# A change to a kernel

A Trainium2 kernel in Tile for eight cores. Each change is traced through the code before it is run; then its result is given, and at the end why.

## The inputs

From the reference program:

~~~python
kernel_name = 'mk_audio_tower_d1_tok_audfeat1024_r4_880198'
~~~

The reference program's inputs, by name, type and shape, before any split over the cores:

~~~text
x: bfloat16 [8, 750, 256]
L0_tok_conv_w: bfloat16 [256, 256, 2]
L0_tok_conv_b: bfloat16 [256]
L0_tok_ln_gamma: bfloat16 [256]
L0_tok_ln_beta: bfloat16 [256]
L0_attn_W_qkv: bfloat16 [256, 3072]
L0_attn_W_out: bfloat16 [1024, 256]
L0_ffn_router_w: bfloat16 [256, 8]
L0_ffn_router_b: bfloat16 [8]
L0_ffn_w1: bfloat16 [8, 256, 2048]
L0_ffn_b1: bfloat16 [8, 2048]
L0_ffn_w2: bfloat16 [8, 1024, 256]
L0_ffn_b2: bfloat16 [8, 256]
~~~

## The kernel

This version passes the check below.

~~~python
from contextlib import ExitStack
import concourse.bass as bass
from concourse import mybir
from concourse.kernels.custom_comms.mesh import tile_mesh_allgather_device
BF = mybir.dt.bfloat16
F32 = mybir.dt.float32
ALU = mybir.AluOpType
ACT = mybir.ActivationFunctionType
AX = mybir.AxisListType
P = 125
NT = 3
T = 375
NE = 8
CAP = 128
EPS = 1e-5
def input_shard_spec():
    return {"x": (("core_a", "core_b", "hbm"), None, None)}
def kernel(tc, ins, outs):
    nc = tc.nc
    out = outs[0]
    x = ins["x"]
    with (
        tc.sbuf_pool(name="const", bufs=1) as cp,
        tc.sbuf_pool(name="work", bufs=2) as wp,
        tc.psum_pool(name="psb", bufs=2) as pb,
        tc.psum_pool(name="psm", bufs=4) as pm,
    ):
        es = ExitStack()
        ap_ = es.enter_context(tc.sbuf_pool(name="early", bufs=1))
        def mm_tile(shape, dtype=F32):
            return pm.tile(shape, dtype, name="mm", tag="mm")
        x_sb = ap_.tile([P, NT, 512], BF, name="x_sb")
        nc.sync.dma_start(
            out=x_sb[:], in_=x[0, :, :].flatten().rearrange("(c p f) -> p c f", c=NT, p=P)
        )
        cw_sb = ap_.tile([128, 2, 512], BF, name="cw_sb")
        nc.scalar.dma_start(
            out=cw_sb[:],
            in_=ins["L0_tok_conv_w"][:, :, :].flatten().rearrange("(c p f) -> p c f", c=2, p=128),
        )
        rows = cp.tile([1, 784], BF, name="rows")
        nc.scalar.dma_start(out=rows[0:1, 0:256], in_=ins["L0_tok_ln_gamma"][None, :])
        nc.scalar.dma_start(out=rows[0:1, 256:512], in_=ins["L0_tok_ln_beta"][None, :])
        nc.scalar.dma_start(out=rows[0:1, 512:520], in_=ins["L0_ffn_router_b"][None, :])
        nc.scalar.dma_start(out=rows[0:1, 520:776], in_=ins["L0_tok_conv_b"][None, :])
        wqkv = ap_.tile([128, 2, 3072], BF, name="wqkv")
        nc.sync.dma_start(out=wqkv[:], in_=ins["L0_attn_W_qkv"].rearrange("(k p) f -> p k f", p=128))
        wout = cp.tile([128, 8, 256], BF, name="wout")
        nc.sync.dma_start(out=wout[:], in_=ins["L0_attn_W_out"].rearrange("(k p) f -> p k f", p=128))
        rw = cp.tile([128, 2, 8], BF, name="rw")
        nc.sync.dma_start(out=rw[:], in_=ins["L0_ffn_router_w"].rearrange("(k p) f -> p k f", p=128))
        b1s = cp.tile([128, 2048], BF, name="b1s")
        nc.gpsimd.memset(b1s[:], 0.0)
        nc.sync.dma_start(out=b1s[0:8, :], in_=ins["L0_ffn_b1"][:, :])
        b2s = cp.tile([8, 256], BF, name="b2s")
        nc.sync.dma_start(out=b2s[:], in_=ins["L0_ffn_b2"][:, :])
        w1 = cp.tile([128, NE, 2, 2048], BF, name="w1")
        w2 = cp.tile([128, NE, 8, 256], BF, name="w2")
        for e in range(NE):
            nc.sync.dma_start(
                out=w1[:, e, :, :], in_=ins["L0_ffn_w1"][e, :, :].rearrange("(k p) f -> p k f", p=128)
            )
            nc.sync.dma_start(
                out=w2[:, e, :, :], in_=ins["L0_ffn_w2"][e, :, :].rearrange("(k p) f -> p k f", p=128)
            )
        onesf = cp.tile([128, 128], BF, name="onesf")
        nc.vector.memset(onesf[:], 1.0)
        ident = cp.tile([128, 128], BF, name="ident")
        nc.gpsimd.affine_select(
            out=ident[:], in_=onesf[:], pattern=[[-1, 128]], compare_op=ALU.is_equal, fill=0.0, base=0,
            channel_multiplier=1,
        )
        half = cp.tile([128, 128], BF, name="half")
        nc.vector.tensor_scalar(out=half[:], in0=ident[:], scalar1=0.5, scalar2=None, op0=ALU.mult)
        ut = cp.tile([128, 128], BF, name="ut")
        nc.gpsimd.affine_select(
            out=ut[:], in_=onesf[:], pattern=[[1, 128]], compare_op=ALU.is_gt, fill=0.0, base=0,
            channel_multiplier=-1,
        )
        iota = cp.tile([128, NE * CAP], F32, name="iota")
        nc.gpsimd.iota(iota[:], pattern=[[1, NE * CAP]], base=0, channel_multiplier=0,
                       allow_small_or_imprecise_dtypes=True)
        ie = cp.tile([128, NE], F32, name="ie")
        nc.gpsimd.iota(ie[:], pattern=[[1, NE]], base=0, channel_multiplier=0,
                       allow_small_or_imprecise_dtypes=True)
        iem8 = cp.tile([128, NE], F32, name="iem8")
        nc.vector.tensor_scalar(out=iem8[:], in0=ie[:], scalar1=-8.0, scalar2=None, op0=ALU.add)
        sel = cp.tile([128, NE, CAP], BF, name="sel")
        nc.vector.memset(sel[:], 1.0)
        nc.gpsimd.affine_select(
            out=sel[:], in_=sel[:], pattern=[[-1, NE], [0, CAP]], compare_op=ALU.is_equal, fill=0.0,
            base=0, channel_multiplier=1,
        )
        neghalf = cp.tile([128, NT], F32, name="neghalf")
        nc.vector.memset(neghalf[:], -0.5)
        gb = cp.tile([128, 520], F32, name="gb")
        g_ps = mm_tile([128, 512])
        nc.tensor.matmul(g_ps[:], lhsT=onesf[0:1, :], rhs=rows[0:1, 0:512], start=True, stop=True)
        nc.scalar.copy(gb[:, 0:512], g_ps[:])
        g_ps2 = mm_tile([128, 8])
        nc.tensor.matmul(g_ps2[:], lhsT=onesf[0:1, :], rhs=rows[0:1, 512:520], start=True, stop=True)
        nc.scalar.copy(gb[:, 512:520], g_ps2[:])
        cwt = ap_.tile([128, 2, 2, 256], BF, name="cwt")
        cwv = cw_sb[:].rearrange("p c (i k) -> p c k i", k=2)
        for k in range(2):
            tp = mm_tile([128, 2, 256], BF)
            for ih in range(2):
                for oc in range(2):
                    nc.tensor.transpose(
                        tp[:, ih, oc * 128:(oc + 1) * 128], cwv[:, oc, k, ih * 128:(ih + 1) * 128], ident[:]
                    )
            nc.scalar.copy(cwt[:, k, :, :], tp[:])
        xt = ap_.tile([128, NT, 4, P], BF, name="xt")
        for c in range(NT):
            tp = mm_tile([128, 4, 128], BF)
            for q in range(4):
                nc.tensor.transpose(tp[:, q, 0:P], x_sb[:, c, q * 128:(q + 1) * 128], ident[0:P, 0:P])
            nc.vector.tensor_copy(xt[:, c, :, :], tp[:, :, 0:P])
        def layernorm_stats(src, c):
            st = wp.tile([P, nc.vector.BN_STATS_DIM], F32, name="st")
            nc.vector.bn_stats(out=st[:], in_=src)
            mv = wp.tile([P, nc.vector.BN_AGGR_DIM], F32, name="mv")
            nc.vector.bn_aggr(out=mv[:], in_=st[:])
            ve = wp.tile([P, 1], F32, name="ve")
            nc.vector.tensor_scalar(out=ve[:], in0=mv[:, 1:2], scalar1=EPS, scalar2=None, op0=ALU.add)
            rstd = wp.tile([P, 1], F32, name="rstd")
            nc.gpsimd.tensor_tensor(out=rstd[:], in0=ve[:], in1=neghalf[0:P, 0:1], op=ALU.pow)
            return mv, rstd
        h = cp.tile([P, NT, 256], F32, name="h")
        n1 = ap_.tile([P, NT, 256], BF, name="n1")
        nT = ap_.tile([128, 2, T], BF, name="nT")
        for c in range(NT):
            ps = mm_tile([P, 256])
            nc.tensor.matmul(ps[:], lhsT=onesf[0:1, 0:P], rhs=rows[0:1, 520:776], start=True, stop=False)
            for k in range(2):
                for ih in range(2):
                    q = k * 2 + ih
                    nc.tensor.matmul(ps[:, ih * 128:(ih + 1) * 128], lhsT=xt[:, c, q, :], rhs=half[:],
                                     start=False, stop=False, skip_group_check=True)
                    nc.tensor.matmul(ps[:], lhsT=xt[:, c, q, :], rhs=cwt[:, k, ih, :], start=False, stop=(q == 3),
                                     skip_group_check=(q != 3))
            mv, rstd = layernorm_stats(ps[:], c)
            t1 = wp.tile([P, 256], F32, name="t1")
            nc.vector.tensor_scalar(out=t1[:], in0=ps[:], scalar1=mv[:, 0:1], scalar2=rstd[:],
                                    op0=ALU.subtract, op1=ALU.mult)
            nc.vector.tensor_tensor(out=t1[:], in0=t1[:], in1=gb[0:P, 0:256], op=ALU.mult)
            nc.vector.tensor_tensor(out=h[:, c, :], in0=t1[:], in1=gb[0:P, 256:512], op=ALU.add)
            mv2, rstd2 = layernorm_stats(h[:, c, :], c)
            nc.vector.tensor_scalar(out=n1[:, c, :], in0=h[:, c, :], scalar1=mv2[:, 0:1], scalar2=rstd2[:],
                                    op0=ALU.subtract, op1=ALU.mult)
            tp = mm_tile([128, 2, 128], BF)
            for k in range(2):
                nc.tensor.transpose(tp[:, k, 0:P], n1[:, c, k * 128:(k + 1) * 128], ident[0:P, 0:P])
            nc.scalar.copy(nT[:, :, c * P:(c + 1) * P], tp[:, :, 0:P])
        vaug = ap_.tile([P, NT, 16, 65], BF, name="vaug")
        nc.vector.memset(vaug[:, :, :, 64:65], 1.0)
        qk = ap_.tile([128, 2, 8, T], BF, name="qk")
        def qk_proj(hp):
            for s in range(2):
                ps = mm_tile([128, T])
                for k in range(2):
                    col = s * 1024 + hp * 128
                    nc.tensor.matmul(ps[:], lhsT=wqkv[:, k, col:col + 128], rhs=nT[:, k, :], start=(k == 0),
                                     stop=(k == 1))
                nc.vector.tensor_copy(qk[:, s, hp, :], ps[:])
        def v_proj(c, half_):
            ps = mm_tile([P, 512])
            for k in range(2):
                col = 2048 + half_ * 512
                nc.tensor.matmul(ps[:], lhsT=nT[:, k, c * P:(c + 1) * P], rhs=wqkv[:, k, col:col + 512],
                                 start=(k == 0), stop=(k == 1))
            nc.vector.tensor_copy(vaug[:, c, half_ * 8:(half_ + 1) * 8, 0:64],
                                  ps[:].rearrange("p (h d) -> p h d", d=64))
        O = ap_.tile([P, NT, 1024], BF, name="O")
        OT = ap_.tile([128, 8, T], BF, name="OT")
        OFF = [0, 375, 625]
        def attn_pair(hp):
            pts = []
            for hh in range(2):
                b = hh * 64
                sc = pb.tile([P, 2, 512], F32, name="sc", tag="big")
                for j in range(3):
                    lo, n = j * P, T - j * P
                    dst = sc[:, 0, 0:375] if j == 0 else (sc[:, 1, 0:250] if j == 1 else sc[:, 1, 250:375])
                    nc.tensor.matmul(dst, lhsT=qk[b:b + 64, 1, hp, lo:lo + P], rhs=qk[b:b + 64, 0, hp, lo:T],
                                     start=True, stop=True)
                pt = wp.tile([P, 750], BF, name="pt", bufs=4)
                nc.scalar.activation(out=pt[:].rearrange("p (b f) -> p b f", b=2), in_=sc[:, :, 0:375],
                                     func=ACT.Exp, scale=0.125)
                for j in range(3):
                    blk = pt[:, OFF[j]:OFF[j] + P]
                    nc.gpsimd.affine_select(out=blk, in_=blk, pattern=[[1, P]], compare_op=ALU.is_ge, fill=0.0,
                                            base=0, channel_multiplier=-1)
                pts.append(pt)
            av = mm_tile([P, 2, 3, 65])
            for hh in range(2):
                pt = pts[hh]
                for i in range(3):
                    for j in range(i + 1):
                        o = OFF[j] + (i - j) * P
                        nc.tensor.matmul(av[:, hh, i, :], lhsT=pt[:, o:o + P], rhs=vaug[:, j, hp * 2 + hh, :],
                                         start=(j == 0), stop=(j == i))
            r = wp.tile([P, 2, 3, 1], F32, name="r")
            nc.vector.reciprocal(r[:], av[:, :, :, 64:65])
            nc.vector.tensor_tensor(
                out=O[:, :, hp * 128:(hp + 1) * 128].rearrange("p i (h d) -> p h i d", h=2),
                in0=av[:, :, :, 0:64], in1=r[:].to_broadcast([P, 2, 3, 64]), op=ALU.mult,
            )
            tp = mm_tile([128, 3, 128], BF)
            for i in range(3):
                nc.tensor.transpose(tp[:, i, 0:P], O[:, i, hp * 128:(hp + 1) * 128], ident[0:P, 0:P])
            nc.vector.tensor_copy(OT[:, hp, :].rearrange("p (i t) -> p i t", i=3), tp[:, :, 0:P])
        for c in range(NT):
            v_proj(c, 0)
        qk_proj(0)
        for c in range(NT):
            v_proj(c, 1)
        for hp in range(8):
            if hp < 7:
                qk_proj(hp + 1)
            attn_pair(hp)
        h2 = cp.tile([P, NT, 256], F32, name="h2")
        n2 = cp.tile([P, NT, 256], BF, name="n2")
        n2T = cp.tile([128, 2, T], BF, name="n2T")
        lg = cp.tile([P, NT, NE], F32, name="lg")
        for c in range(NT):
            ps = mm_tile([P, 256])
            for hp in range(8):
                nc.tensor.matmul(ps[:], lhsT=OT[:, hp, c * P:(c + 1) * P], rhs=wout[:, hp, :], start=(hp == 0),
                                 stop=(hp == 7))
            nc.vector.tensor_tensor(out=h2[:, c, :], in0=ps[:], in1=h[:, c, :], op=ALU.add)
            mv, rstd = layernorm_stats(h2[:, c, :], c)
            nc.vector.tensor_scalar(out=n2[:, c, :], in0=h2[:, c, :], scalar1=mv[:, 0:1], scalar2=rstd[:],
                                    op0=ALU.subtract, op1=ALU.mult)
            tp = mm_tile([128, 2, 128], BF)
            for k in range(2):
                nc.tensor.transpose(tp[:, k, 0:P], n2[:, c, k * 128:(k + 1) * 128], ident[0:P, 0:P])
            nc.scalar.copy(n2T[:, :, c * P:(c + 1) * P], tp[:, :, 0:P])
            lp = mm_tile([P, NE])
            for k in range(2):
                nc.tensor.matmul(lp[:], lhsT=n2T[:, k, c * P:(c + 1) * P], rhs=rw[:, k, :], start=(k == 0),
                                 stop=(k == 1))
            nc.vector.tensor_tensor(out=lg[:, c, :], in0=lp[:], in1=gb[0:P, 512:520], op=ALU.add)
        es.close()
        lp_ = tc.sbuf_pool(name="late", bufs=1, reuse_waits="tile")
        lp_ = es.enter_context(lp_)
        mx = cp.tile([P, NT, 1], F32, name="mx")
        nc.vector.tensor_reduce(out=mx[:], in_=lg[:], axis=AX.X, op=ALU.max)
        ge = cp.tile([P, NT, NE], F32, name="ge")
        nc.vector.tensor_tensor(out=ge[:], in0=lg[:], in1=mx[:].to_broadcast([P, NT, NE]), op=ALU.is_ge)
        nc.vector.tensor_tensor(out=ge[:], in0=ge[:], in1=iem8[0:P, None, :].to_broadcast([P, NT, NE]), op=ALU.mult)
        idx = cp.tile([P, NT, 1], F32, name="idx")
        nc.vector.tensor_reduce(out=idx[:], in_=ge[:], axis=AX.X, op=ALU.min)
        oh = cp.tile([P, NT, NE], BF, name="oh")
        nc.vector.tensor_tensor(out=oh[:], in0=iem8[0:P, None, :].to_broadcast([P, NT, NE]),
                                in1=idx[:].to_broadcast([P, NT, NE]), op=ALU.is_equal)
        cum = mm_tile([P, NT, NE])
        for c in range(NT):
            for c2 in range(c + 1):
                nc.tensor.matmul(cum[:, c, :], lhsT=(ut if c2 == c else onesf)[0:P, 0:P], rhs=oh[:, c2, :],
                                 start=(c2 == 0), stop=(c2 == c))
        rk = cp.tile([P, NT, NE], F32, name="rk")
        nc.vector.tensor_tensor(out=rk[:], in0=cum[:], in1=oh[:], op=ALU.mult)
        rank = cp.tile([P, NT, 1], F32, name="rank")
        nc.vector.tensor_reduce(out=rank[:], in_=rk[:], axis=AX.X, op=ALU.add)
        slot = cp.tile([P, NT, 1], F32, name="slot")
        nc.vector.tensor_scalar(out=idx[:], in0=idx[:], scalar1=8.0, scalar2=float(CAP), op0=ALU.add, op1=ALU.mult)
        nc.vector.tensor_tensor(out=slot[:], in0=idx[:], in1=rank[:], op=ALU.add)
        perm = lp_.tile([P, NT, NE * CAP], BF, name="perm")
        for c in range(NT):
            nc.vector.tensor_scalar(out=perm[:, c, :], in0=iota[0:P, :], scalar1=slot[:, c, :], scalar2=None,
                                    op0=ALU.is_equal)
        xg = lp_.tile([128, 2, NE * CAP], BF, name="xg")
        for hf in range(2):
            for k in range(2):
                ps = mm_tile([128, 512])
                for c in range(NT):
                    nc.tensor.matmul(ps[:], lhsT=n2[:, c, k * 128:(k + 1) * 128],
                                     rhs=perm[:, c, hf * 512:(hf + 1) * 512], start=(c == 0), stop=(c == NT - 1))
                nc.scalar.copy(xg[:, k, hf * 512:(hf + 1) * 512], ps[:])
        permT = lp_.tile([128, NE, T], BF, name="permT")
        for c in range(NT):
            tp = mm_tile([128, NE, 128], BF)
            for e in range(NE):
                nc.tensor.transpose(tp[:, e, 0:P], perm[:, c, e * CAP:(e + 1) * CAP], ident[0:P, 0:P])
            nc.vector.tensor_copy(permT[:, :, c * P:(c + 1) * P], tp[:, :, 0:P])
        ohT = lp_.tile([8, NT, P], BF, name="ohT")
        tp = mm_tile([8, NT, 128], BF)
        for c in range(NT):
            nc.tensor.transpose(tp[:, c, 0:P], oh[:, c, :], ident[0:P, 0:P])
        nc.vector.tensor_copy(ohT[:], tp[:, :, 0:P])
        Y = lp_.tile([128, NE, 256], BF, name="Y")
        for e in range(NE):
            z = wp.tile([128, 8, CAP], BF, name="z")
            rhs = [xg[:, k, e * CAP:(e + 1) * CAP] for k in range(2)]
            for hf in range(2):
                hps = pb.tile([128, 2, 4, CAP], F32, name="hps", tag="big")
                for ag in range(2):
                    for m in range(4):
                        col = ag * 1024 + (hf * 4 + m) * 128
                        dst = hps[:, ag, m, :]
                        for k in range(2):
                            nc.tensor.matmul(dst, lhsT=w1[:, e, k, col:col + 128], rhs=rhs[k], start=(k == 0),
                                             stop=False)
                        nc.tensor.matmul(dst, lhsT=b1s[:, col:col + 128], rhs=sel[:, e, :], start=False, stop=True)
                th = wp.tile([128, 4, CAP], F32, name="th")
                nc.scalar.activation(out=th[:], in_=hps[:, 1, :, :], func=ACT.Tanh, scale=0.5)
                nc.vector.scalar_tensor_tensor(out=z[:, hf * 4:(hf + 1) * 4, :], in0=th[:], scalar=1.0,
                                               in1=hps[:, 0, :, :], op0=ALU.add, op1=ALU.mult)
            yps = mm_tile([128, 2, CAP])
            for dh in range(2):
                for m in range(8):
                    nc.tensor.matmul(yps[:, dh, :], lhsT=w2[:, e, m, dh * 128:(dh + 1) * 128], rhs=z[:, m, :],
                                     start=(m == 0), stop=(m == 7))
            yT = wp.tile([128, 2, CAP], BF, name="yT")
            nc.scalar.mul(yT[:], yps[:], 0.5)
            tp = mm_tile([128, 256], BF)
            for dh in range(2):
                nc.tensor.transpose(tp[:, dh * 128:(dh + 1) * 128], yT[:, dh, :], ident[:])
            nc.vector.tensor_copy(Y[:, e, :], tp[:])
        fin = lp_.tile([P, NT, 256], BF, name="fin")
        for c in range(NT):
            ps = mm_tile([P, 256])
            for e in range(NE):
                nc.tensor.matmul(ps[:], lhsT=permT[:, e, c * P:(c + 1) * P], rhs=Y[:, e, :], start=(e == 0),
                                 stop=False)
            nc.tensor.matmul(ps[:], lhsT=ohT[:, c, :], rhs=b2s[:], start=False, stop=True)
            nc.vector.tensor_tensor(out=fin[:, c, :], in0=ps[:], in1=h2[:, c, :], op=ALU.add)
        every = lp_.tile([P, 8, NT * 256], BF, name="every")
        tile_mesh_allgather_device(tc, every[:], fin[:].rearrange("p c d -> p (c d)"), "R p f -> S p R f",
                                   replica_groups=[list(range(8))])
        for r in range(8):
            nc.sync.dma_start(out=out[r, :, :].rearrange("(c p) d -> p c d", p=P),
                              in_=every[:, r, :].rearrange("p (c d) -> p c d", c=NT))
        es.close()
~~~

## The check

Each version is built for the chip and then run in the instruction-level simulator with its race detector on. The run must end, and the outputs must be finite and agree with the reference within bounds. A version can fail by a data race, a semaphore race, a deadlock, NaN or inf, wrong values, a read of memory that it has not written, or a refusal by the build. The simulator fills memory that was never written with NaN and refuses most reads of bytes that still belong to an earlier tile. Tile gives a tile its slot at its first write; tiles of one tag take their slots in the order in which the code first writes them, while other ready work may be reordered; a deadlock over slots is found when the kernel is built.

## Change 1, to the kernel above

~~~diff
--- before.py
+++ after.py
@@ -1,11 +1,14 @@
 from contextlib import ExitStack
 import concourse.bass as bass
 from concourse import mybir
-from concourse.kernels.custom_comms.mesh import tile_mesh_allgather_device
+from concourse.libnrt import PhysicalAddress, get_dma_mask_from_physical, logical_to_physical_core_id
 BF = mybir.dt.bfloat16
 F32 = mybir.dt.float32
+F16 = mybir.dt.float16
+I32 = mybir.dt.int32
 ALU = mybir.AluOpType
 ACT = mybir.ActivationFunctionType
+EngineType = mybir.EngineType
 AX = mybir.AxisListType
 P = 125
 NT = 3
@@ -29,22 +32,25 @@
         ap_ = es.enter_context(tc.sbuf_pool(name="early", bufs=1))
         def mm_tile(shape, dtype=F32):
             return pm.tile(shape, dtype, name="mm", tag="mm")
+        xv = x[0, :, :].flatten().rearrange("(c p f) -> p c f", c=NT, p=P)
         x_sb = ap_.tile([P, NT, 512], BF, name="x_sb")
-        nc.sync.dma_start(
-            out=x_sb[:], in_=x[0, :, :].flatten().rearrange("(c p f) -> p c f", c=NT, p=P)
-        )
+        nc.sync.dma_start(out=x_sb[:, 0, :], in_=xv[:, 0, :])
         cw_sb = ap_.tile([128, 2, 512], BF, name="cw_sb")
         nc.scalar.dma_start(
             out=cw_sb[:],
             in_=ins["L0_tok_conv_w"][:, :, :].flatten().rearrange("(c p f) -> p c f", c=2, p=128),
         )
+        for c in range(1, NT):
+            nc.sync.dma_start(out=x_sb[:, c, :], in_=xv[:, c, :])
         rows = cp.tile([1, 784], BF, name="rows")
+        nc.scalar.dma_start(out=rows[0:1, 520:776], in_=ins["L0_tok_conv_b"][None, :])
         nc.scalar.dma_start(out=rows[0:1, 0:256], in_=ins["L0_tok_ln_gamma"][None, :])
         nc.scalar.dma_start(out=rows[0:1, 256:512], in_=ins["L0_tok_ln_beta"][None, :])
+        wqkv = ap_.tile([128, 2, 3072], BF, name="wqkv")
+        wqv = ins["L0_attn_W_qkv"].rearrange("(k p) f -> p k f", p=128)
+        for s3 in (2, 0, 1):
+            nc.sync.dma_start(out=wqkv[:, :, s3 * 1024:(s3 + 1) * 1024], in_=wqv[:, :, s3 * 1024:(s3 + 1) * 1024])
         nc.scalar.dma_start(out=rows[0:1, 512:520], in_=ins["L0_ffn_router_b"][None, :])
-        nc.scalar.dma_start(out=rows[0:1, 520:776], in_=ins["L0_tok_conv_b"][None, :])
-        wqkv = ap_.tile([128, 2, 3072], BF, name="wqkv")
-        nc.sync.dma_start(out=wqkv[:], in_=ins["L0_attn_W_qkv"].rearrange("(k p) f -> p k f", p=128))
         wout = cp.tile([128, 8, 256], BF, name="wout")
         nc.sync.dma_start(out=wout[:], in_=ins["L0_attn_W_out"].rearrange("(k p) f -> p k f", p=128))
         rw = cp.tile([128, 2, 8], BF, name="rw")
@@ -77,7 +83,7 @@
             out=ut[:], in_=onesf[:], pattern=[[1, 128]], compare_op=ALU.is_gt, fill=0.0, base=0,
             channel_multiplier=-1,
         )
-        iota = cp.tile([128, NE * CAP], F32, name="iota")
+        iota = cp.tile([128, NE * CAP], F16, name="iota")
         nc.gpsimd.iota(iota[:], pattern=[[1, NE * CAP]], base=0, channel_multiplier=0,
                        allow_small_or_imprecise_dtypes=True)
         ie = cp.tile([128, NE], F32, name="ie")
@@ -162,43 +168,41 @@
                     col = s * 1024 + hp * 128
                     nc.tensor.matmul(ps[:], lhsT=wqkv[:, k, col:col + 128], rhs=nT[:, k, :], start=(k == 0),
                                      stop=(k == 1))
-                nc.vector.tensor_copy(qk[:, s, hp, :], ps[:])
+                (nc.scalar.copy if s == 0 else nc.vector.tensor_copy)(qk[:, s, hp, :], ps[:])
         def v_proj(c, half_):
             ps = mm_tile([P, 512])
             for k in range(2):
                 col = 2048 + half_ * 512
                 nc.tensor.matmul(ps[:], lhsT=nT[:, k, c * P:(c + 1) * P], rhs=wqkv[:, k, col:col + 512],
                                  start=(k == 0), stop=(k == 1))
-            nc.vector.tensor_copy(vaug[:, c, half_ * 8:(half_ + 1) * 8, 0:64],
-                                  ps[:].rearrange("p (h d) -> p h d", d=64))
+            (nc.scalar.copy if half_ == 0 else nc.vector.tensor_copy)(
+                vaug[:, c, half_ * 8:(half_ + 1) * 8, 0:64], ps[:].rearrange("p (h d) -> p h d", d=64))
         O = ap_.tile([P, NT, 1024], BF, name="O")
         OT = ap_.tile([128, 8, T], BF, name="OT")
         OFF = [0, 375, 625]
         def attn_pair(hp):
-            pts = []
-            for hh in range(2):
-                b = hh * 64
-                sc = pb.tile([P, 2, 512], F32, name="sc", tag="big")
-                for j in range(3):
-                    lo, n = j * P, T - j * P
+            pt = wp.tile([P, 2, 750], BF, name="pt", bufs=3)
+            scs = [pb.tile([P, 2, 512], F32, name="sc", tag="big") for _ in range(2)]
+            for j in range(3):
+                for hh in range(2):
+                    b, sc = hh * 64, scs[hh]
+                    lo = j * P
                     dst = sc[:, 0, 0:375] if j == 0 else (sc[:, 1, 0:250] if j == 1 else sc[:, 1, 250:375])
                     nc.tensor.matmul(dst, lhsT=qk[b:b + 64, 1, hp, lo:lo + P], rhs=qk[b:b + 64, 0, hp, lo:T],
                                      start=True, stop=True)
-                pt = wp.tile([P, 750], BF, name="pt", bufs=4)
-                nc.scalar.activation(out=pt[:].rearrange("p (b f) -> p b f", b=2), in_=sc[:, :, 0:375],
+            for hh in range(2):
+                nc.scalar.activation(out=pt[:, hh, :].rearrange("p (b f) -> p b f", b=2), in_=scs[hh][:, :, 0:375],
                                      func=ACT.Exp, scale=0.125)
-                for j in range(3):
-                    blk = pt[:, OFF[j]:OFF[j] + P]
-                    nc.gpsimd.affine_select(out=blk, in_=blk, pattern=[[1, P]], compare_op=ALU.is_ge, fill=0.0,
-                                            base=0, channel_multiplier=-1)
-                pts.append(pt)
+            for j in range(3):
+                blk = pt[:, :, OFF[j]:OFF[j] + P]
+                nc.gpsimd.affine_select(out=blk, in_=blk, pattern=[[0, 2], [1, P]], compare_op=ALU.is_ge, fill=0.0,
+                                        base=0, channel_multiplier=-1)
             av = mm_tile([P, 2, 3, 65])
             for hh in range(2):
-                pt = pts[hh]
                 for i in range(3):
                     for j in range(i + 1):
                         o = OFF[j] + (i - j) * P
-                        nc.tensor.matmul(av[:, hh, i, :], lhsT=pt[:, o:o + P], rhs=vaug[:, j, hp * 2 + hh, :],
+                        nc.tensor.matmul(av[:, hh, i, :], lhsT=pt[:, hh, o:o + P], rhs=vaug[:, j, hp * 2 + hh, :],
                                          start=(j == 0), stop=(j == i))
             r = wp.tile([P, 2, 3, 1], F32, name="r")
             nc.vector.reciprocal(r[:], av[:, :, :, 64:65])
@@ -266,6 +270,21 @@
         slot = cp.tile([P, NT, 1], F32, name="slot")
         nc.vector.tensor_scalar(out=idx[:], in0=idx[:], scalar1=8.0, scalar2=float(CAP), op0=ALU.add, op1=ALU.mult)
         nc.vector.tensor_tensor(out=slot[:], in0=idx[:], in1=rank[:], op=ALU.add)
+        cnt = mm_tile([1, NE])
+        for c in range(NT):
+            nc.tensor.matmul(cnt[:], lhsT=onesf[0:P, 0:1], rhs=oh[:, c, :], start=(c == 0), stop=(c == NT - 1))
+        cnt_i = lp_.tile([1, NE], I32, name="cnt_i")
+        nc.vector.tensor_scalar(out=cnt_i[:], in0=cnt[:], scalar1=1.0, scalar2=float(CAP), op0=ALU.max, op1=ALU.min)
+        regs = [nc.tensor.alloc_register(name=f"cnt{e}") for e in range(NE)]
+        one_r = nc.tensor.alloc_register(name="one")
+        nc.tensor.reg_mov(one_r, 1)
+        sreg = [nc.tensor.shape_register(e) for e in range(NE)]
+        for g in range(2):
+            nc.tensor.load(regs[g * 4:(g + 1) * 4], cnt_i[0:1, g * 4:(g + 1) * 4])
+            nc.tensor.move_shape(
+                sreg[g * 4:(g + 1) * 4],
+                [[(one_r, r), (one_r, one_r), (one_r, one_r), (one_r, one_r)] for r in regs[g * 4:(g + 1) * 4]],
+            )
         perm = lp_.tile([P, NT, NE * CAP], BF, name="perm")
         for c in range(NT):
             nc.vector.tensor_scalar(out=perm[:, c, :], in0=iota[0:P, :], scalar1=slot[:, c, :], scalar2=None,
@@ -292,17 +311,18 @@
         Y = lp_.tile([128, NE, 256], BF, name="Y")
         for e in range(NE):
             z = wp.tile([128, 8, CAP], BF, name="z")
-            rhs = [xg[:, k, e * CAP:(e + 1) * CAP] for k in range(2)]
+            dyn = lambda ap: ap.shape_from_register(sreg[e])
+            rhs = [dyn(xg[:, k, e * CAP:(e + 1) * CAP]) for k in range(2)]
             for hf in range(2):
                 hps = pb.tile([128, 2, 4, CAP], F32, name="hps", tag="big")
                 for ag in range(2):
                     for m in range(4):
                         col = ag * 1024 + (hf * 4 + m) * 128
-                        dst = hps[:, ag, m, :]
+                        dst = dyn(hps[:, ag, m, :])
                         for k in range(2):
                             nc.tensor.matmul(dst, lhsT=w1[:, e, k, col:col + 128], rhs=rhs[k], start=(k == 0),
                                              stop=False)
-                        nc.tensor.matmul(dst, lhsT=b1s[:, col:col + 128], rhs=sel[:, e, :], start=False, stop=True)
+                        nc.tensor.matmul(dst, lhsT=b1s[:, col:col + 128], rhs=dyn(sel[:, e, :]), start=False, stop=True)
                 th = wp.tile([128, 4, CAP], F32, name="th")
                 nc.scalar.activation(out=th[:], in_=hps[:, 1, :, :], func=ACT.Tanh, scale=0.5)
                 nc.vector.scalar_tensor_tensor(out=z[:, hf * 4:(hf + 1) * 4, :], in0=th[:], scalar=1.0,
@@ -310,7 +330,7 @@
             yps = mm_tile([128, 2, CAP])
             for dh in range(2):
                 for m in range(8):
-                    nc.tensor.matmul(yps[:, dh, :], lhsT=w2[:, e, m, dh * 128:(dh + 1) * 128], rhs=z[:, m, :],
+                    nc.tensor.matmul(dyn(yps[:, dh, :]), lhsT=w2[:, e, m, dh * 128:(dh + 1) * 128], rhs=dyn(z[:, m, :]),
                                      start=(m == 0), stop=(m == 7))
             yT = wp.tile([128, 2, CAP], BF, name="yT")
             nc.scalar.mul(yT[:], yps[:], 0.5)
@@ -318,6 +338,7 @@
             for dh in range(2):
                 nc.tensor.transpose(tp[:, dh * 128:(dh + 1) * 128], yT[:, dh, :], ident[:])
             nc.vector.tensor_copy(Y[:, e, :], tp[:])
+        every = lp_.tile([P, NT, 8, 256], BF, name="every")
         fin = lp_.tile([P, NT, 256], BF, name="fin")
         for c in range(NT):
             ps = mm_tile([P, 256])
@@ -326,10 +347,28 @@
                                  stop=False)
             nc.tensor.matmul(ps[:], lhsT=ohT[:, c, :], rhs=b2s[:], start=False, stop=True)
             nc.vector.tensor_tensor(out=fin[:, c, :], in0=ps[:], in1=h2[:, c, :], op=ALU.add)
-        every = lp_.tile([P, 8, NT * 256], BF, name="every")
-        tile_mesh_allgather_device(tc, every[:], fin[:].rearrange("p c d -> p (c d)"), "R p f -> S p R f",
-                                   replica_groups=[list(range(8))])
-        for r in range(8):
-            nc.sync.dma_start(out=out[r, :, :].rearrange("(c p) d -> p c d", p=P),
-                              in_=every[:, r, :].rearrange("p (c d) -> p c d", c=NT))
+        nc.vector.tensor_copy(every[:, :, 0, :], fin[:])
+        ov = out.rearrange("r (c p) d -> p c r d", p=P)
+        with tc.collective(replica_groups=[list(range(8))], shared_outs=[every[:]], sems=NT) as cc:
+            for arm in tc.SwitchCoreId([EngineType.Pool, EngineType.SP], n=128):
+                me = arm.pa.phys
+                base = arm.logical - arm.logical % 8
+                rank = arm.logical % 8
+                if rank:
+                    dst = logical_to_physical_core_id(base)
+                    pa = PhysicalAddress.from_phys(dst, node_id=arm.node_id_4)
+                    for c in range(NT):
+                        cc.remote_dma(
+                            every[:, c, rank, :], fin[:, c, :], remote_sem=cc.sems[c], pid=pa.pnc,
+                            routing_id=pa.rid, dma_engine_mask=get_dma_mask_from_physical(me, dst),
+                        )
+                else:
+                    cc.wait_entry_barrier(synchronizes=[every[:]])
+                    for c in range(NT):
+                        inc = 0
+                        for r in range(1, 8):
+                            m = get_dma_mask_from_physical(logical_to_physical_core_id(base + r), me)
+                            inc += bin(m).count("1")
+                        cc.wait_inc(cc.sems[c], inc, acquire=[every[:, c, :, :]])
+                        nc.sync.dma_start(out=ov[:, c, :, :], in_=every[:, c, :, :])
         es.close()
~~~

### Trace

**Step 1. The hunks in order.**
- Imports: `tile_mesh_allgather_device` goes; physical-core helpers, F16, I32 and `EngineType` arrive.
- Loads: `x_sb` comes in three DMAs, `wqkv` in three column blocks; the `rows` order changes.
- `iota` becomes F16.
- Half of the `qk` and `vaug` evacuations move to ScalarE.
- `attn_pair`: one `pt` of [P,2,750] with bufs=3; two `sc` tiles (tag "big") are live together; the masks are merged.
- Routing: `cnt` (tag "mm"), `cnt_i`, nine TensorE registers and eight shape registers.
- Expert loop: `dyn(...)` on the moving operands and outputs of the w1, bias and w2 matmuls.
- Tail: `every` is [P,NT,8,256]; a hand-written gather to rank 0 with three semaphores replaces the helper and the eight stores.

**Step 2. Do the split loads cover what is read?** `x_sb[:, 0, :]` and then c=1,2 cover all three chunks. `wqkv` with s3=2,0,1 covers columns 2048–3071, 0–1023 and 1024–2047. `rows` keeps the ranges 0–255, 256–511, 512–519 and 520–775. Each reader uses the same tile, so Tile's access tracking orders it behind the DMAs. Nothing is lost.

**Step 3. Is F16 exact enough for `iota`?** The values run 0..1023, and fp16 holds every integer up to 2048. `perm` compares them with fp32 `slot[:, c, :]`; VectorE computes in fp32 internally, so equality stays exact. The first is 0 and the last is 1023; both are representable.

**Step 4. Space.** In bytes per partition: w1 and w2 take 98304, the rest of const about 27144, early 55876. Work takes about 20424, with `pt` at 3 × 3000 = 9000 against 4 × 1500 before. The total is about 201748. The Trainium skill's SBUF page gives about 208 KiB usable, which is 212992. About 11 KB remain. Late (about 35 KB) sits where early was.

**Step 5. Do the interleaved score matmuls collide or clear each other?** Each `sc` is 2 × 512 fp32, two banks. Two "big" slots use four banks and "mm" uses four, eight in all. For j=0, hh=0 reads partitions 0–63 and writes `scs[0]` bank 0; hh=1 reads 64–127 and writes `scs[1]`. Different row tiles therefore never share a bank. j=1 writes columns 0–249 of bank 1 and j=2 writes 250–374 with `start=True`. By the PSUM page, that clears bits and not data, and each is a single-matmul group. The columns of j=1 survive.

Slots: pair hp+1 needs both "big" slots, which are released by pair hp's two Exp instructions. Those depend only on the matmuls ahead of them, so no cycle forms.

**Step 6. The merged mask.** `pt[:, :, OFF[j]:OFF[j] + P]` is [P,2,125]; pattern `[[0, 2], [1, P]]` gives index f − p for both heads. For j=0 it keeps f ≥ p, as before. The `av` matmuls read `pt[:, hh, o:o + P]`; with i=2, j=1, o = 375+125 = 500, up to 625, inside block j=1 (375–624). The last, i=2 j=2, is 625–749. The bounds hold.

**Step 7. The counts.** `cnt` contracts 125 partitions of ones with `oh` over three chunks, yielding tokens per expert. Clamping to 1..128 goes to int32 SBUF in `cnt_i`. Its PSUM source is the single tensor input, which is legal. `nc.tensor.load` reads `cnt_i[0:1, 0:4]` and then `4:8`, both after the write of the same tile. The exact form of `move_shape` lies outside the printed lines; the first entry of each row plainly makes the free size cnt[e].

The counts over eight experts sum to 375, averaging about 47. If all were 128 they would sum to 1024, so most counts must be below CAP: at most two can reach 128.

**Step 8. What does an expert now write in `hps`?** `dst = dyn(hps[:, ag, m, :])`, with matmuls over k=0, k=1 and the bias, all of them with `dyn` on the moving side. Take a count of 47 as an illustration. For ag=1, m=0 the columns 0–46 of 128 are written; m=1 writes 128–174; m=3 writes 384–430. The passing version wrote all 128 columns of every m, since `xg` held zeros in empty slots and `sel` supplied a bias there.

Who writes 47–127? No memset of `hps` appears in the hunk or in the loop. The next statement is still `nc.scalar.activation(out=th[:], in_=hps[:, 1, :, :], func=ACT.Tanh, scale=0.5)`, whose input is full width, 4 × 128. `scalar_tensor_tensor` likewise reads all of `hps[:, 0, :, :]`. Neither carries `dyn`.

**Step 9. What lies in those columns?** Tag "big" belonged to `sc` until now. An `sc` wrote partitions 0–124 and columns 0–374 of each bank. For m=0 the columns 47–127 on partitions 0–124 hold scores of the earlier tile. Partitions 125–127 were written by no "big" tile, and columns 375–511 were not written on any partition; those are NaN in the simulator. So the first Tanh of an expert with a count under 128 reads another tile's bytes and also never-written bytes.

**Step 10. Does the count mask this before it matters?** The values in `z` beyond cnt are not taken by the second matmul, because `rhs=dyn(z[:, m, :])` stops at cnt. That keeps the NaN in `z` out of `yps`. But `yps` itself is written only at `dyn(yps[:, dh, :])`, and `nc.scalar.mul(yT[:], yps[:], 0.5)` reads all 256 columns, so an "mm" slot's old bytes go into `yT`, then through the transpose into `Y` rows beyond cnt.

`permT` is zero in those rows, so finite leftovers would vanish in the final sum, whereas NaN would not. Arithmetic might thus have survived, yet the read itself is what the check refuses, and it occurs already at the Tanh.

**Step 11. The gather.** `fin` is written by VectorE before each `remote_dma`. The slice `every[:, c, rank, :]` is distinct per rank, and `every[:, :, 0, :]` is filled locally. Rank 0 waits `cc.wait_inc(cc.sems[c], inc, acquire=[...])` on one semaphore per chunk, with `inc` summing the mask bits of seven senders. Each chunk's semaphore gets increments only from sends of that chunk, so a later chunk cannot satisfy an earlier wait. What `cc` does at entry on the sender's side is not printed. Only rank 0 stores to `out`, and which cores' outputs are compared is not printed either. No fault is established here, and it comes after the expert loop anyway.

**Step 12. Weighing.** The loads, the mask, the banks, the counts and the space hold. The shape registers shorten the writes to `hps` and `yps`, while Tanh, the fused multiply and the scaling keep full-width reads. As the counts sum to 375 over eight experts, this happens on every schedule. The first meeting is the Tanh over `hps[:, 1, :, :]`, expected to be refused as a read of bytes never written or still another tile's. NaN on the way is the second possibility. A pass would need the bookkeeping to count a shortened write as a full one.

Verdict before the run: it reads memory that it has not written, or goes out of bounds (chance of passing: 17 in 100).

### Result

The version read memory that it had not written, or went out of bounds.

~~~text
concourse.bass_interp.WorkerFailure: Worker process crashed during simulation: 1 (exit code 1), 2 (exit code 1), 3 (exit code 1), 4 (exit code 1), 5 (exit code 1), 6 (exit code 1), 7 (exit code 1), 8 (exit code 1)
Worker 1 raised RuntimeError: Attempt to read data for psum tensor hps_877 (id: 87) accessed memory that's potentially conflicting with
- sc_656 (line 185, id: 64)
(The other workers' errors are in this exception's `raised`, and on stderr.)
~~~

## Trying a fix

Steps 8 and 9 found this: worker 1's read of `hps_877` meets bytes still owned by `sc_656`, because `dyn(hps[:, ag, m, :])` stops at the count. A repair must write every column read; zeroing before the matmuls keeps all shortened shapes. `yps` from step 10 gets the same.

~~~diff
--- before.py
+++ after.py
@@ -316,4 +316,5 @@
             for hf in range(2):
                 hps = pb.tile([128, 2, 4, CAP], F32, name="hps", tag="big")
+                nc.vector.memset(hps[:], 0.0)
                 for ag in range(2):
                     for m in range(4):
@@ -329,4 +330,5 @@
                                                in1=hps[:, 0, :, :], op0=ALU.add, op1=ALU.mult)
             yps = mm_tile([128, 2, CAP])
+            nc.vector.memset(yps[:], 0.0)
             for dh in range(2):
                 for m in range(8):
~~~

The zeroes make all 1024 columns of `hps` and 256 of `yps` their own bytes. `start=True` clears bits and not data, so tails stay zero through Tanh, `z`, `yT` and `Y`, where `permT` is zero anyway. No space is added, and Tile orders each memset before the matmuls. The main risk is the gather after the expert loop, which the crash kept from being tested. Chance of passing: 77 in 100.

The patched version passed the check.

The pass confirms steps 8 and 9: with its own bytes in every column read, `hps` no longer meets another tile's, and the later gather holds in the simulator too (the patched version was not run on a chip). The patch removes the refused read and keeps every `dyn`. The "must" in the try is too strong: narrowing the reads to the columns written would also meet the rule. The `yps` memset was not tested alone.

## Why change 1 failed

The deciding rule, no read of bytes that still belong to an earlier tile, comes from the check and the message. Before the change full-width matmuls protected these lines: zeros in `xg` and the bias through `sel` filled every column.

A chip has no such check, and the outputs there would likely be the same with and without the patch (not run). Stale `z` columns are excluded by `dyn(z[:, m, :])`, and stale `yps` columns meet zeros in `permT`, harmless while finite.

The trace in hindsight. Steps 8 and 9 decide the verdict and hold. Step 5 is too strong in saying that the Exp instructions depend only on the matmuls ahead of them: each also writes `pt`, and from the fourth pair on its slot waits for the readers of an earlier `pt`; still no cycle forms. Step 11 is wrong that rank 0 itself waits: `cc.wait_inc` only declares the count and holds no engine, and the later store that reads the chunk named in `acquire=` is what waits. Recounted and correct: 375 tokens, about 201748 bytes (the widths of the statistics tiles are not printed), columns 0–46, 128–174 and 384–430 for a count of 47. The full read of `yps` in step 10 is covered in the patched version by the second memset. Step 7 left `move_shape` and step 11 left the entry of `cc` to lines not printed; the patched version keeps both unchanged and passes, which settles them for the simulator only.

To carry over. When the writes to a tile are shortened, by a register or otherwise, check that each later reader of that tile stays within what was written, or that the rest is initialised by a write to that same tile.
